# A change to a kernel

A Trainium2 kernel in raw Bass. Each change is traced through the code before it is run; then its result is given, and at the end why.

## The inputs

From the reference program:

~~~python
kernel_name = 'mk_vit_tower_d1_tok_img1024_r4_7b8331'
~~~

The reference program's inputs, by name, type and shape:

~~~text
x: float32 [8, 512, 256, 4]
L0_tok_weight: float32 [256, 4]
L0_tok_weighted_sum: float32 [256, 256]
L0_attn_qkv_w: float32 [768, 256]
L0_attn_qkv_b: float32 [768]
L0_attn_out_w: float32 [256, 256]
L0_attn_out_b: float32 [256]
L0_ffn_Wg: float32 [256, 8]
L0_ffn_bg: float32 [8]
L0_ffn_W1: float32 [8, 256, 1024]
L0_ffn_b1: float32 [8, 1024]
L0_ffn_W2: float32 [8, 1024, 256]
L0_ffn_b2: float32 [8, 256]
~~~

## The kernel

This version passes the check below. Parts that the changes do not touch are left out, as marked.

~~~python
from contextlib import ExitStack
import concourse.bass as bass
from concourse import mybir
F32 = mybir.dt.float32
F32R = mybir.dt.float32r
F16 = mybir.dt.float16
I32 = mybir.dt.int32
ALU = mybir.AluOpType
ACT = mybir.ActivationFunctionType
AX = mybir.AxisListType
P = 128
BATCHES = 8
TOKENS = 512
TT = TOKENS // P
D = 256
DK = D // P
TAPS = 4
XK = D * TAPS // P
HEADS = 16
HD = D // HEADS
GROUPS = HEADS // 4
QKV = 3 * D
EXPERTS = 8
HIDDEN = 1024
HM = HIDDEN // P
CHUNKS = EXPERTS * HM
LAG = 3
HBUFS = 4
UNITS = GROUPS * TT
LN_EPS = 1e-5
NORM_EPS = 1e-12
SCORE_SCALE = HD ** -0.5
ONE_BITS = 127 << 23
EXPONENT = 0x7F800000
RSQRT_GUESS = 0x5F3759DF
TOP = 2.0 ** 14
FLOOR = 2.0 ** -40
def attention_order(alone=False):
    steps = []
    for t in range(TT):
        steps += [(MIX[t - 1] - 0.05 if t else 0.3, "split", t), (MIX[t], "mix", t),
                  (9.0 + 1.5 * t, "ln1_turn", t), (10.55 + 1.5 * t, "qkv", t), (10.6 + 1.5 * t, "rotate", t),
                  (17.1 + 1.5 * t, "unit", t), (18.6 + 1.5 * t, "stack", t), (20 + 1.5 * t, "qk_turn", t)]
    steps += [(6.8, "ln1", 0), (13.65, "qk_norm", 0), (15.8, "qk_norm", 1)]
    if alone:
        order = ["ln1_turn 0", "ln1_turn 1", "qkv 0", "rotate 0", "ln1_turn 2", "qkv 1", "rotate 1", "qk_norm 0",
                 "unit 0", "ln1_turn 3", "qkv 2", "stack 0", "rotate 2", "unit 1", "qkv 3", "qk_turn 0", "stack 1",
                 "rotate 3", "qk_norm 1", "qk_turn 1", "unit 2", "stack 2", "unit 3", "qk_turn 2", "stack 3",
                 "qk_turn 3"]
        places = {name: 8 + 0.1 * k for k, name in enumerate(order)}
        steps = [(places.get(f"{stage} {n}", at), stage, n) for at, stage, n in steps]
    first = 25.6
    for n in range(2 * UNITS):
        steps += [(first + PACE * n, "scores", n), (first + PACE * (n + 0.8), "halves", n)]
    for u in range(UNITS):
        steps.append((first + PACE * (2 * u + 3) + 0.1, "weigh", u))
    for g in range(GROUPS):
        steps += [(first + PACE * (8 * (g + 1) + 1) + 0.15, "out_copy", g),
                  (first + PACE * (8 * (g + 1) + 3) + 0.2, "out_turn", g)]
    tail = first + PACE * (2 * UNITS + 4) + 1
    for t in range(TT):
        steps += [(tail + t, "att_turn", t), (tail + t + 1.1, "project", t), (tail + 7.6 + 0.8 * t, "ln2_turn", t),
                  (tail + 8.5 + 0.8 * t, "logits", t)]
    steps += [(tail + 5.2, "ln2", 0), (tail + 11.2, "gates", 0), (tail + 12.7, "gates_turn", 0),
              (tail + 13.7, "bias2", 0)]
    steps.sort(key=lambda s: s[0])
    return steps
PACE = 0.66
MIX = [2.1, 3.5, 4.9, 6.3]
PIECES = 4
def bodies():
# ... lines 72 to 80 left out
    def merge(waiting, hand, done=0):
        waiting, order = sorted(waiting, key=lambda s: s[0]), []
        for c in range(CHUNKS + LAG):
            if c < CHUNKS:
                if c >= done:
                    order.append(("f1", c))
                if c == HM // 2:
                    order.append(("hand_acc", 0))
                while waiting and waiting[0][0] < c + 0.5:
                    order.append(waiting.pop(0)[1:])
            else:
                while waiting:
                    order.append(waiting.pop(0)[1:])
                if hand and c == CHUNKS:
                    order.append(("hand_x", 0))
            if c >= LAG:
                order.append(("f2", c - LAG))
                if (c - LAG) % HM == HM - 1:
                    order.append(("acc", (c - LAG) // HM))
            while waiting and waiting[0][0] < c + 1:
                order.append(waiting.pop(0)[1:])
        return order
# ... lines 103 to 107 left out
               ("logits", TT - 1): [("hand_x", 0), ("f1", 0)],
               ("gates", 0): [("f1", 1)]}
    first = [("mix_weights", 0)]
    for step in attention_order(alone=True):
        first += [step[1:]] + between.get(step[1:], [])
    return first, merge(attention + prep, True, done=2), merge(attention, True), merge([], False)
def exps_first(order):
    order = list(order)
    for k in range(len(order) - 1):
        if order[k][0] == "f1" and order[k + 1][0] == "scores":
            order[k], order[k + 1] = order[k + 1], order[k]
    return order
class Signal:
    def __init__(self, sem, per_batch):
        self.sem, self.per_batch = sem, per_batch
    def at(self, batch, count):
        return batch * self.per_batch + count
def wait(eng, signal, batch, count):
    value = signal.at(batch, count)
    if not (isinstance(value, int) and value <= 0):
        eng.wait_ge(signal.sem, value)
class Chain:
    def __init__(self, sem):
        self.sem, self.per_batch, self.count = sem, None, 0
    def start(self, batch):
        if self.count:
            self.per_batch = self.count
        self.batch, self.count = batch, 0
    def link(self, eng, ins):
        ins.then_inc(self.sem, 1)
        self.count += 1
        base = 0 if self.per_batch is None else self.batch * self.per_batch
        eng.wait_ge(self.sem, base + self.count)
def build(nc, x_t, mix_w, mix_sum_t, qkv_w_t, qkv_b, out_w_t, out_b, gate_w, gate_b, w1, b1_t, w2, b2,
          rope_cos, rope_sin, unit, out):
    first_order, second_order, merged, last_order = bodies()
    w1_parts = nc.dram_tensor("w1_parts", [EXPERTS, P, 2, DK, HIDDEN], F16, kind="Internal").ap()
    w2_parts = nc.dram_tensor("w2_parts", [EXPERTS, P, 2, HM, D], F16, kind="Internal").ap()
    with ExitStack() as ctx:
        def sb(name, shape, dt=F32):
            return ctx.enter_context(nc.sbuf_tensor(name, shape, dt))
        def bank(name):
            return ctx.enter_context(nc.psum_tensor(name, [P, 512], F32))
        def two_banks(name):
            return ctx.enter_context(nc.psum_tensor(name, [P, 2, 512], F32))
        def sem(name):
            return ctx.enter_context(nc.semaphore(name))
        def signal(name, per_batch):
            return Signal(sem(name), per_batch)
# ... lines 157 to 161 left out
        qkvb = sb("qkvb", [P, QKV])
# ... lines 163 to 170 left out
        unscale = sb("unscale", [P, EXPERTS])
        raw = sb("raw", [P, 4096])
        w1s = [sb(f"w1s{i}", [P, 2, DK, HIDDEN], F16) for i in range(2)]
        w2s = [sb(f"w2s{i}", [P, 2, HM, D], F16) for i in range(2)]
# ... lines 175 to 179 left out
        qk = sb("qk", [P, TT, 2 * D])
# ... lines 181 to 183 left out
        qt = sb("qt", [P, HEADS // 2, TOKENS], F16)
        kt = sb("kt", [P, HEADS // 2, TOKENS], F16)
        v1 = sb("v1", [P, 2, TT, HEADS, 2, HD], F16)
        probs = [sb(f"probs{i}", [P, 4, TOKENS]) for i in range(2)]
        halves = [p[:].rearrange("p j t -> p (j t)").bitcast(F16).rearrange("p (s j t) -> p s j t", s=2, j=4)
                  for p in probs]
        exps = [qk[:, 2 * i:2 * i + 2, :] for i in range(2)]
        xh = sb("xh", [P, XK, P], F32R)
        xl = sb("xl", [P, XK, P], F32R)
        units_at = probs[1]
        squares = probs[0][:, 0, :]
        osb = tmp_b
        att = normed
        stats = sb("stats", [P, TT, 2, 3])
# ... lines 198 to 200 left out
        ss = sb("ss", [P, TT, 2 * HEADS])
# ... lines 202 to 212 left out
        x16 = sb("x16", [P, 2, DK, TOKENS], F16)
        gwn = sb("gwn", [P, TT, EXPERTS])
        gw = sb("gw", [P, TT, EXPERTS])
        gs = sb("gs", [P, TT])
        accn = sb("accn", [P, TT, D])
        acc = sb("acc", [P, TT, D])
        h32 = [sb(f"h32_{i}", [P, TOKENS]) for i in range(2)]
# ... lines 220 to 234 left out
        bank_o = bank("bank_o")
# ... lines 236 to 254 left out
        scale_v = Chain(sem("scale_v"))
# ... lines 256 to 271 left out
        qkv_out = signal("qkv_out", 2 * TT)
        squared = signal("squared", TT)
        cosined = signal("cosined", TT)
        summed = signal("summed", TT)
# ... lines 276 to 279 left out
        qt_out = signal("qt_out", TT)
        kt_out = signal("kt_out", TT)
        scored = signal("scored", 4 * UNITS)
        exped = signal("exped", 2 * UNITS)
        halved = signal("halved", 2 * UNITS)
        weighed = signal("weighed", UNITS)
        o_out = signal("o_out", GROUPS)
# ... lines 287 to 302 left out
        gt_out = signal("gt_out", 1)
        b2_done = signal("b2_done", 2)
        att_v = Chain(sem("att_v"))
        accn_ready = signal("accn_ready", 2)
        handed_x = signal("handed_x", 1)
        handed_acc = signal("handed_acc", 2)
        z_ready = signal("z_ready", CHUNKS)
        h_hi = signal("h_hi", 2 * CHUNKS)
        h_lo = signal("h_lo", CHUNKS)
        f2_done = signal("f2_done", CHUNKS)
        gate_unscaled = signal("gate_unscaled", EXPERTS)
        acc_done = signal("acc_done", EXPERTS * TT)
        stored = signal("stored", 32)
        block = ctx.enter_context(nc.Block())
        def score_banks(n, alone):
            return both_h if alone and n % 2 else both_s
        def qkv_banks(t, alone):
            return bank_h if alone and t % 2 else bank_s
        def qk_turn_bank(a, alone):
            return (bank_f if alone else bank_s)[a][:, :].bitcast(F16).rearrange("p (h t) -> p h t", t=P)
        def stack_slots(t, a):
            high, low = ((stack[:, 0, :, 0:4:2, :], stack[:, 0, :, 1:4:2, :]) if a == 0 else
                         (stack[:, 1, :, 0:2, :], stack[:, 1, :, 2:4, :]))
            values = units_at[:, t % 2, a * D:(a + 1) * D].rearrange("p (h d) -> p h d", d=HD)
            return high, low, values.unsqueeze(2).broadcast_to([P, HEADS, 2, HD])
        def piece(p, part):
            half, quarter = divmod(p % PIECES, PIECES // 2)
            w = (w2s if half else w1s)[p // PIECES % 2]
            cut = slice(1024 * quarter, 1024 * (quarter + 1))
            return (w[:, part].rearrange("p k n -> p (k n)")[:, cut],
                    raw[:, 2048 * half:2048 * (half + 1)][:, cut], scl[:, half:half + 1])
        def run(eng, steps):
            def ordered(steps_):
                return exps_first(steps_) if eng is nc.scalar else steps_
            for stage, n in first_order:
                steps(stage, n, 0 if stage == "f1" else None, 0)
            for stage, n in ordered(second_order):
                steps(stage, n, 0, 1)
            with eng.Fori(1, BATCHES - 1) as i:
                for stage, n in ordered(merged):
                    steps(stage, n, i, i + 1)
            for stage, n in last_order:
                steps(stage, n, BATCHES - 1, None)
# ... lines 346 to 353 left out
        def make_mix(eng, half):
            rows = made.rearrange("p (k o) -> p k o", o=D)
            eng.wait_ge(mix_in[0], 32)
            if half:
                eng.wait_ge(mix_in[1], 16)
            for k in range(XK)[half_x[half]]:
                ins = eng.tensor_tensor(rows[:, k, :], sums[:, k % DK, :], taps[:, k // DK, :], ALU.mult)
            ins.then_inc(mix_made[half], 1)
        @block.sync
        def _(sp):
            def load_x(b, tiles):
                for t in tiles:
                    wait(sp, x_lo, b, 2 * (t - 1))
                    wait(sp, x_hi, b, 2 * (t - 1))
                    sp.dma_start(xraw[t % 2][:], x_t[b * TT + t]).then_inc(x_in[t % 2].sem, 16)
# ... lines 369 to 383 left out
            def load_raw(e):
                if e:
                    sp.wait_ge(parts_lo, PIECES * (e - 1) + PIECES // 2)
                else:
                    sp.wait_ge(set_lo, 4)
                sp.dma_start(raw[:, 0:2048].rearrange("p (k n) -> p k n", k=DK),
                             w1[e].rearrange("(k p) n -> p k n", p=P)).then_inc(raw_in[0], 16)
                if e:
                    sp.wait_ge(parts_lo, PIECES * e)
                sp.dma_start(raw[:, 2048:4096].rearrange("p (k n) -> p k n", k=HM),
                             w2[e].rearrange("(k p) n -> p k n", p=P)).then_inc(raw_in[1], 16)
            def store_parts(e):
                sp.wait_ge(parts_hi, PIECES * (e + 1))
                sp.wait_ge(parts_lo, PIECES * (e + 1))
                sp.dma_start(w1_parts[e], w1s[e % 2][:]).then_inc(parts_out[e % 2], 16)
                sp.dma_start(w2_parts[e], w2s[e % 2][:]).then_inc(parts_out[e % 2], 16)
            def load_expert(b, e):
                s = e % 2
                wait(sp, z_ready, b, HM * (e - 1))
                sp.dma_start(w1s[s][:], w1_parts[e]).then_inc(w1_in[s].sem, 16)
                wait(sp, f2_done, b, HM * (e - 1))
                sp.dma_start(w2s[s][:], w2_parts[e]).then_inc(w2_in[s].sem, 16)
            def store(b):
                for half in range(2):
                    tiles = slice(TT // 2 * half, TT // 2 * (half + 1))
                    wait(sp, acc_done, b, EXPERTS * TT - TT // 2 * (1 - half))
                    sp.dma_start(out[b].rearrange("(t p) d -> p t d", p=P)[:, tiles], acc[:, tiles])\
                      .then_inc(stored.sem, 16)
# ... lines 412 to 428 left out
            def body(b, more, far):
                if more:
                    load_x(b + 1, [2, 3])
                for e in range(2, EXPERTS):
                    load_expert(b, e)
                if far:
                    load_x(b + 2, [0, 1])
                if more:
                    load_expert(b + 1, 0)
                    load_expert(b + 1, 1)
                store(b)
# ... lines 440 to 445 left out
        def _(pool):
            def steps(stage, n, fb, ab):
# ... lines 448 to 452 left out
                elif stage == "rotate":
                    wait(pool, qkv_out, ab, 2 * n + 1)
                    wait(pool, summed, ab, n)
                    wait(pool, b2_done, ab, 0)
                    pool.tensor_tensor(tmp_a[:].rearrange("p (h d) -> p h d", d=HD),
                                       qk[:, n, :].rearrange("p (h d) -> p h d", d=HD),
                                       cos[:, n, :].unsqueeze(1).broadcast_to([P, 2 * HEADS, HD]), ALU.mult)\
                        .then_inc(cosined.sem, 1)
                elif stage == "projections":
                    pool.wait_ge(v_max, 1)
                    pool.partition_all_reduce(vmxr[:], vmx[:], P, bass.bass_isa.ReduceOp.max).then_inc(v_max_all, 1)
                elif stage == "reduce":
                    pool.wait_ge(maxima, 3 * (n + 1))
                    if n:
                        pool.wait_ge(scales, n)
                    pool.partition_all_reduce(mxr[:], mx[:], P, bass.bass_isa.ReduceOp.max).then_inc(maxima_all, 1)
                elif stage == "qkv" and n == TT - 1:
                    wait(pool, ln1_out, ab, TT)
                    pool.tensor_tensor(resid[:], resid[:], outb[:].unsqueeze(1).broadcast_to([P, TT, D]),
                                       ALU.add).then_inc(resid_biased.sem, 1)
            make_mix(pool, 1)
            pool.memset(v1[:, 0, :, :, 1, :], 1.0)
            pool.memset(v1[:, 1, :, :, 1, :], 0.0).then_inc(pool_consts, 1)
            pool.wait_ge(consts_in, 16 * 9)
            pool.tensor_copy(ident16[:], ident[:]).then_inc(pool_consts, 1)
            run(pool, steps)
        @block.scalar
        def _(act):
            def copy(out_ap, in_ap):
                return act.activation(out_ap, in_ap, ACT.Copy)
            def take_turned(t, a, b, alone):
                dst, done = ((qt, qt_out), (kt, kt_out))[a]
                wait(act, stack_turned, b, 2 * t + a + 1)
                wait(act, scored, b, 0)
                copy(dst[:, :, t * P:(t + 1) * P], qk_turn_bank(a, alone)).then_inc(done.sem, 1)
            def split_x(b, t):
                wait(act, x_in[t % 2], b, 16 * (t // 2 + 1))
                for half in range(2):
                    wait(act, x_used, b, 2 * (t - 1) + half + 1)
                    copy(xh[:, half_x[half]], xraw[t % 2][:, half_x[half]]).then_inc(x_hi.sem, 1)
            def steps(stage, n, fb, ab):
# ... lines 494 to 507 left out
                    copy(turned_h[:, n % 2], tile_ps[n % 2]).then_inc(ln1_hi.sem, 1)
                elif stage == "rotate":
                    wait(act, qkv_out, ab, 2 * n + 1)
                    wait(act, summed, ab, n)
                    wait(act, weighed, ab, 0)
                    act.activation(squares, qk[:, n, :], ACT.Square).then_inc(squared.sem, 1)
                elif stage == "stack":
                    wait(act, qk_unit, ab, n + 1)
                    for a in range(2):
                        wait(act, stack_turned, ab, 2 * (n - 1) + a + 1)
                        high, _, unit_qk = stack_slots(n, a)
                        copy(high, unit_qk).then_inc(stack_hi.sem, 1)
                        if n:
                            take_turned(n - 1, a, ab, fb is None)
                elif stage == "qk_turn" and n == TT - 1:
                    for a in range(2):
                        take_turned(n, a, ab, fb is None)
                elif stage == "scores":
                    wait(act, scored, ab, 2 * n + 2)
                    wait(act, qk_unit, ab, TT)
                    wait(act, halved, ab, n - 1)
                    act.activation(exps[n % 2], score_banks(n, fb is None)[:, :, :], ACT.Exp, scale=SCORE_SCALE)\
                       .then_inc(exped.sem, 1)
                elif stage == "out_copy":
                    wait(act, weighed, ab, 4 * (n + 1))
                    wait(act, o_turned, ab, n)
                    copy(osb[:], bank_o[:, :]).then_inc(o_out.sem, 1)
                elif stage == "att_turn":
                    wait(act, att_turned, ab, n + 1)
# ... lines 537 to 548 left out
                elif stage == "gates":
                    wait(act, logit, ab, 1)
                    act.activation(eg[:], lg[:], ACT.Exp, scale=-1.0).then_inc(gexp.sem, 1)
                elif stage == "gates_turn":
                    wait(act, gturned, ab, 1)
                    copy(wt, bank_m[0:EXPERTS, :]).then_inc(gt_out.sem, 1)
                elif stage == "f1":
# ... lines 556 to 558 left out
                    act.activation(h32[n % 2][:], bank_h[n % 2][:, :], ACT.Relu,
                                   bias=b1s[:, e, m:m + 1]).then_inc(h_hi.sem, 1)
                    wait(act, f2_done, fb, n - HBUFS + 1)
                    act.activation(hh[n % HBUFS][:], bank_h[n % 2][:, :], ACT.Relu,
                                   bias=b1s[:, e, m:m + 1]).then_inc(h_hi.sem, 1)
                elif stage == "parts" and n >= PIECES:
                    e, p = divmod(n, PIECES)
                    act.wait_ge(scales, e + 1)
                    if e >= 2 and p == 0:
                        act.wait_ge(parts_out[e % 2], 32 * (e // 2))
                        wait(act, z_ready, 0, HM * (e - 1))
                    if e >= 2 and p == PIECES // 2:
                        wait(act, f2_done, 0, HM * (e - 1))
                    high, cut, scale = piece(n, 0)
                    act.activation(high, cut, ACT.Copy, scale=scale).then_inc(parts_hi, 1)
            run(act, steps)
        @block.tensor
        def _(pe):
            def parts(out_ap, high, low, w, lo_w, start=True, stop=True):
                n = len(high)
                for k in range(n):
                    pe.matmul(out_ap, high[k], w[k], start=start and k == 0, stop=False, skip_group_check=True)
                    pe.matmul(out_ap, high[k], lo_w[k], start=False, stop=False, skip_group_check=True)
                    last = pe.matmul(out_ap, low[k], w[k], start=False, stop=stop and k == n - 1,
                                     skip_group_check=True)
                return last
            def turn(signal_, t, source):
                for k in range(DK):
                    last = pe.transpose(tile_ps[t % 2][:, k, :], source(k), ident[:])
                last.then_inc(signal_.sem, 1)
            def steps(stage, n, fb, ab):
# ... lines 590 to 632 left out
                elif stage == "qk_turn":
                    if fb is not None:
                        wait(pe, qkv_out, ab, 2 * TT)
                    if n == 0 and fb is None:
                        pe.wait_ge(pool_consts, 2)
                    for a in range(2):
# ... lines 639 to 641 left out
                        for h in range(HEADS // 2):
                            last = pe.transpose(turned[:, h, :],
                                                stack[:, a, 2 * h:2 * h + 2, :, :].rearrange("p h s d -> p (h s d)"),
                                                ident16[:])
                        last.then_inc(stack_turned.sem, 1)
                elif stage == "scores":
                    (g, tile), half = divmod(n // 2, TT), n % 2
                    if n == 0:
                        wait(pe, qt_out, ab, TT)
                        wait(pe, kt_out, ab, TT)
                        wait(pe, qkv_out, ab, 2 * TT)
                    wait(pe, exped, ab, n - (1 if fb is None else 0))
                    for j in range(2):
                        h = 4 * g + 2 * half + j
                        lo = 64 * j
                        pe.matmul(score_banks(n, fb is None)[:, j, :], kt[lo:lo + 64, h // 2, tile * P:(tile + 1) * P],
                                  qt[lo:lo + 64, h // 2, :], start=True, stop=True).then_inc(scored.sem, 1)
                elif stage == "weigh":
                    g, tile = divmod(n, TT)
                    wait(pe, halved, ab, 2 * (n + 1))
                    if n == 0:
                        wait(pe, qkv_out, ab, 2 * TT)
                        wait(pe, ln1_lo, ab, TT)
                    if tile == 0:
                        wait(pe, o_out, ab, g)
                    for vp, pp in ((0, 0), (1, 0), (0, 1)):
                        for j in range(4):
                            h = 4 * g + j
                            last = pe.matmul(bank_o[32 * j:32 * j + 32, :],
                                             v1[:, vp, tile, h, :, :].rearrange("p s d -> p (s d)"),
                                             halves[n % 2][:, pp, j, :], start=(tile == 0 and vp + pp == 0),
                                             stop=(tile == TT - 1 and pp == 1), skip_group_check=True)
                    last.then_inc(weighed.sem, 1)
                elif stage == "out_turn":
                    wait(pe, o_out, ab, n + 1)
                    wait(pe, att_out, ab, n)
                    wait(pe, ln1_lo, ab, TT)
                    for t in range(TT):
                        last = pe.transpose(turn_ps[:, t, :], osb[:, t * P:(t + 1) * P], ident[:])
                    last.then_inc(o_turned.sem, 1)
                elif stage == "att_turn":
                    wait(pe, att_out, ab, GROUPS)
# ... lines 684 to 688 left out
                elif stage == "project":
                    wait(pe, att_hi, ab, n + 1)
                    wait(pe, att_lo, ab, n + 1)
                    wait(pe, exped, ab, 2 * UNITS)
                    wait(pe, h2_out, ab, n - 1)
                    last = parts(bank_s[n % 2][:, 0:D], [turned_h[:, n % 2, k, :] for k in range(DK)],
                                 [turned_l[:, n % 2, k, :] for k in range(DK)], [outw[:, 0, k, :] for k in range(DK)],
                                 [outw[:, 1, k, :] for k in range(DK)])
                    last.then_inc(projected.sem, 1)
                elif stage == "ln2_turn":
                    wait(pe, ln2_out, ab, n + 1)
# ... lines 700 to 703 left out
                elif stage == "logits":
# ... lines 705 to 707 left out
                    for k in range(DK):
                        last = pe.matmul(bank_s[0][:, n * EXPERTS:(n + 1) * EXPERTS], wide[:, n % 2, k, :], gatew[:, k, :],
                                         start=(k == 0), stop=(k == DK - 1), skip_group_check=True)
                    last.then_inc(gated.sem, 1)
                elif stage == "gates_turn":
                    wait(pe, gweight, ab, 1)
# ... lines 714 to 741 left out
                elif stage == "f2":
                    e, m = divmod(n, HM)
                    wait(pe, h_lo, fb, n + 1)
                    if m == 0 and isinstance(fb, int) and fb == 0:
                        pe.wait_ge(parts_lo, PIECES * (e + 1))
                    elif m == 0:
                        wait(pe, w2_in[e % 2], fb - 1, 16 * (e // 2 + 1))
# ... lines 749 to 756 left out
                        pe.matmul(o, high, w[:, 1, m, :], start=False, stop=False, skip_group_check=True)
                        last = pe.matmul(o, low, w[:, 0, m, :], start=False, stop=(m == HM - 1),
                                         skip_group_check=True)
                    last.then_inc(f2_done.sem, 1)
            run(pe, steps)
        @block.vector
        def _(dve):
            def rsqrt(v, cut):
                a, b, c = y1[:, cut], y2[:, cut], y3[:, cut]
                att_v.link(dve, dve.tensor_scalar(b.bitcast(I32), v.bitcast(I32), 1, None,
                                                  ALU.logical_shift_right))
                att_v.link(dve, dve.tensor_scalar(a.bitcast(I32), b.bitcast(I32), -1.0, float(RSQRT_GUESS),
                                                  ALU.mult, ALU.add))
                for _ in range(3):
                    att_v.link(dve, dve.scalar_tensor_tensor(b, a, -0.5, a, ALU.mult, ALU.mult))
                    att_v.link(dve, dve.tensor_tensor(c, b, v, ALU.mult))
                    att_v.link(dve, dve.scalar_tensor_tensor(a, c, 1.5, a, ALU.add, ALU.mult))
            def norm_scale(b):
                dve.tensor_tensor(gap[:], stats[:, :, 0, 1], stats[:, :, 1, 1], ALU.subtract)
                dve.tensor_tensor(mean[:], stats[:, :, 0, 1], stats[:, :, 1, 1], ALU.add)
                att_v.link(dve, dve.tensor_tensor(var[:], stats[:, :, 0, 2], stats[:, :, 1, 2], ALU.add))
                dve.tensor_scalar(mean[:], mean[:], 0.5, None, ALU.mult)
                att_v.link(dve, dve.scalar_tensor_tensor(gap[:], gap[:], 0.25, gap[:], ALU.mult, ALU.mult))
                att_v.link(dve, dve.scalar_tensor_tensor(var[:], var[:], 1.0 / D, gap[:], ALU.mult, ALU.add))
                att_v.link(dve, dve.tensor_scalar(var[:], var[:], LN_EPS, None, ALU.add))
                rsqrt(var[:], slice(0, TT))
            def steps(stage, n, fb, ab):
                if stage == "split":
                    if n == 0:
                        att_v.start(ab)
                    wait(dve, x_in[n % 2], ab, 16 * (n // 2 + 1))
                    for half in range(2):
                        wait(dve, x_hi, ab, 2 * n + half + 1)
                        wait(dve, x_used, ab, 2 * (n - 1) + half + 1)
# ... lines 791 to 799 left out
                elif stage == "projections":
                    scale_values()
                    for w, cut in ((qkvw, raw_qkv), (outw, raw_out)):
                        high, low = (w[:, part].rearrange("p k n -> p (k n)") for part in range(2))
                        dve.wait_ge(set_hi, 3 if w is qkvw else 4)
                        dve.tensor_tensor(low, cut, high.bitcast(F32), ALU.subtract).then_inc(set_lo, 1)
                elif stage == "mix":
                    wait(dve, x_used, ab, 2 * (n + 1))
# ... lines 808 to 826 left out
                elif stage == "qkv":
                    wait(dve, qkv_done, ab, n + 1)
                    if n == 0:
                        wait(dve, weighed, ab, 0)
                    at_qk, at_v = qkv_banks(n, fb is None)
                    dve.tensor_tensor(qk[:, n, :], at_qk[:, :], qkvb[:, 0:2 * D], ALU.add).then_inc(qkv_out.sem, 1)
                    values = tmp_b[:, 0:D]
                    wait(dve, summed, ab, n)
                    att_v.link(dve, dve.tensor_tensor(values, at_v[:, 0:D], qkvb[:, 2 * D:QKV], ALU.add))
                    values = values.rearrange("p (h d) -> p h d", d=HD)
                    att_v.link(dve, dve.tensor_copy(v1[:, 0, n, :, 0, :], values))
                    dve.tensor_tensor(v1[:, 1, n, :, 0, :], values, v1[:, 0, n, :, 0, :], ALU.subtract)\
                       .then_inc(qkv_out.sem, 1)
                elif stage == "rotate":
                    row = qk[:, n, :]
                    wait(dve, qkv_out, ab, 2 * n + 2)
                    pairs = row.rearrange("p (h f two) -> p h f two", f=HD // 2, two=2)
                    swapped = tmp_b[:].rearrange("p (h f two) -> p h f two", f=HD // 2, two=2)
# ... lines 845 to 849 left out
                    wait(dve, cosined, ab, n + 1)
                    wait(dve, squared, ab, n + 1)
                    dve.tensor_tensor(row, tmp_a[:], tmp_b[:], ALU.add)
                    dve.tensor_reduce(ss[:, n, :], squares.rearrange("p (h d) -> p h d", d=HD), AX.X, ALU.add)\
                       .then_inc(summed.sem, 1)
                elif stage == "qk_norm":
                    wait(dve, summed, ab, TT // 2 * (n + 1))
                    cut = slice(n * TT * HEADS, (n + 1) * TT * HEADS)
                    flat = ss[:].rearrange("p t h -> p (t h)")[:, cut]
                    att_v.link(dve, dve.tensor_scalar(flat, flat, NORM_EPS * NORM_EPS, None, ALU.max))
                    rsqrt(flat, cut)
                elif stage == "unit":
                    wait(dve, weighed, ab, 0)
                    scale = y1[:, n * 2 * HEADS:(n + 1) * 2 * HEADS].unsqueeze(2)\
                        .broadcast_to([P, 2 * HEADS, HD])
# ... lines 865 to 867 left out
                elif stage == "stack":
                    wait(dve, qk_unit, ab, n + 1)
                    for a in range(2):
                        high, low, unit_qk = stack_slots(n, a)
                        wait(dve, stack_hi, ab, 2 * n + a + 1)
                        wait(dve, stack_turned, ab, 2 * (n - 1) + a + 1)
                        dve.tensor_tensor(low, unit_qk, high, ALU.subtract).then_inc(stack_ready.sem, 1)
                elif stage == "halves":
                    u, half = divmod(n, 2)
                    high, low = (halves[u % 2][:, part, 2 * half:2 * half + 2, :] for part in range(2))
                    wait(dve, exped, ab, n + 1)
                    if half == 0:
                        wait(dve, weighed, ab, u - 1)
                    att_v.link(dve, dve.tensor_copy(high, exps[n % 2]))
                    dve.tensor_tensor(low, exps[n % 2], high, ALU.subtract).then_inc(halved.sem, 1)
                elif stage == "out_turn":
                    wait(dve, o_turned, ab, n + 1)
# ... lines 885 to 917 left out
                elif stage == "gates":
# ... lines 919 to 929 left out
                    wait(dve, gweight, ab, 1)
                    dve.tensor_copy(gwn[:], wg[:]).then_inc(accn_ready.sem, 1)
                elif stage == "bias2":
                    wait(dve, b2_done, ab, 2)
# ... lines 934 to 942 left out
                elif stage == "hand_acc":
                    wait(dve, stored, fb, 0)
                    wait(dve, acc_done, fb, 0)
                    wait(dve, accn_ready, fb, 2)
                    dve.tensor_copy(gw[:], gwn[:]).then_inc(handed_acc.sem, 1)
                    dve.tensor_copy(acc[:], accn[:]).then_inc(handed_acc.sem, 1)
                elif stage == "acc":
                    wait(dve, f2_done, fb, HM * (n + 1))
                    wait(dve, handed_acc, fb, 2)
                    wait(dve, acc_done, fb, TT * n)
                    dve.tensor_scalar(gs[:], gw[:, :, n], unscale[:, n:n + 1], None, ALU.mult)\
                       .then_inc(gate_unscaled.sem, 1)
                    wait(dve, gate_unscaled, fb, n + 1)
                    for t in range(TT):
                        dve.scalar_tensor_tensor(acc[:, t, :], bank_f[t // 2][:, t % 2 * D:(t % 2 + 1) * D],
                                                 gs[:, t:t + 1], acc[:, t, :], ALU.mult, ALU.add)\
                           .then_inc(acc_done.sem, 1)
                elif stage == "maxima":
                    e, second = divmod(n, 2)
# ... lines 962 to 967 left out
                    dve.tensor_reduce(mx[:, second:second + 1], raw[:, 2048 * second:2048 * (second + 1)], AX.X,
                                      ALU.max, apply_absolute_value=True).then_inc(maxima, 1)
                elif stage == "scales":
                    make_scales(n)
                elif stage == "parts":
                    high, _, _ = piece(n, 0)
                    low, cut, scale = piece(n, 1)
                    if n < PIECES:
                        dve.tensor_scalar(high, cut, scale, None, ALU.mult).then_inc(parts_hi, 1)
                    dve.wait_ge(parts_hi, n + 1)
                    dve.scalar_tensor_tensor(low, cut, scale, high, ALU.mult, ALU.subtract).then_inc(parts_lo, 1)
# ... lines 979 to 1018 left out
_OUTS = [((8, 512, 256), "float32")]
def _rope_tables(np):
    pos = np.arange(TOKENS, dtype=np.float32)
    half = HD // 2
    inv = (np.float32(1.0) / np.power(np.float32(2500), np.arange(half, dtype=np.float32) / np.float32(half)))
    theta = (pos[:, None] * inv.astype(np.float32)[None, :]).astype(np.float32)
    s, c = np.sin(theta), np.cos(theta)
    cos = np.repeat(c, 2, axis=1)
    sin = np.stack([-s, s], axis=-1).reshape(TOKENS, HD)
    return [np.ascontiguousarray(a.reshape(TT, P, HD).transpose(1, 0, 2)).astype(np.float32) for a in (cos, sin)]
def kernel(**inputs):
# ... lines 1030 to 1056 left out
    for name, a in laid.items():
        a = _np.ascontiguousarray(a)
        arrays[f"in_{name}_dram"] = a
        args.append(nc.dram_tensor(f"in_{name}_dram", a.shape, _mybir.dt.from_np(a.dtype), kind="ExternalInput").ap())
    for n, (shape, dtype) in enumerate(_OUTS):
        dt = _mybir.dt.from_np(_np.dtype(dtype))
        args.append(nc.dram_tensor(f"out_{n}_dram", shape, dt, kind="ExternalOutput").ap())
# ... lines 1064 to 1068 left out
~~~

## The check

Each version is built for the chip and then run in the instruction-level simulator with its race detector on. The run must end, and the outputs must be finite and agree with the reference within bounds. A version can fail by a data race, a semaphore race, a deadlock, NaN or inf, wrong values, a read of memory that it has not written, or a refusal by the build. The simulator fills memory that was never written with NaN and refuses most reads of bytes that still belong to an earlier tile.

## Change 1, to the kernel above

~~~diff
--- before.py
+++ after.py
@@ -41,7 +41,7 @@
         steps += [(MIX[t - 1] - 0.05 if t else 0.3, "split", t), (MIX[t], "mix", t),
                   (9.0 + 1.5 * t, "ln1_turn", t), (10.55 + 1.5 * t, "qkv", t), (10.6 + 1.5 * t, "rotate", t),
                   (17.1 + 1.5 * t, "unit", t), (18.6 + 1.5 * t, "stack", t), (20 + 1.5 * t, "qk_turn", t)]
-    steps += [(6.8, "ln1", 0), (13.65, "qk_norm", 0), (15.8, "qk_norm", 1)]
+    steps += [(6.8, "ln1", 0), (14.7, "qk_norm", 0), (19.2, "qk_norm", 1)]
     if alone:
         order = ["ln1_turn 0", "ln1_turn 1", "qkv 0", "rotate 0", "ln1_turn 2", "qkv 1", "rotate 1", "qk_norm 0",
                  "unit 0", "ln1_turn 3", "qkv 2", "stack 0", "rotate 2", "unit 1", "qkv 3", "qk_turn 0", "stack 1",
@@ -108,7 +108,7 @@
                ("logits", TT - 1): [("hand_x", 0), ("f1", 0)],
                ("gates", 0): [("f1", 1)]}
     first = [("mix_weights", 0)]
-    for step in attention_order(alone=True):
+    for step in [s for s in attention_order(alone=True) if s[1] != "halves"]:
         first += [step[1:]] + between.get(step[1:], [])
     return first, merge(attention + prep, True, done=2), merge(attention, True), merge([], False)
 def exps_first(order):
@@ -184,6 +184,8 @@
         qt = sb("qt", [P, HEADS // 2, TOKENS], F16)
         kt = sb("kt", [P, HEADS // 2, TOKENS], F16)
         v1 = sb("v1", [P, 2, TT, HEADS, 2, HD], F16)
+        v_first = w2s[1][:].rearrange("p s k d -> p (s k d)").bitcast(F32)\
+            .rearrange("p (t h s d) -> p t h s d", t=TT, h=HEADS, s=2)
         probs = [sb(f"probs{i}", [P, 4, TOKENS]) for i in range(2)]
         halves = [p[:].rearrange("p j t -> p (j t)").bitcast(F16).rearrange("p (s j t) -> p s j t", s=2, j=4)
                   for p in probs]
@@ -191,7 +193,7 @@
         xh = sb("xh", [P, XK, P], F32R)
         xl = sb("xl", [P, XK, P], F32R)
         units_at = probs[1]
-        squares = probs[0][:, 0, :]
+        squares = [probs[0][:, t, :] for t in range(TT)]
         osb = tmp_b
         att = normed
         stats = sb("stats", [P, TT, 2, 3])
@@ -213,7 +215,6 @@
         x16 = sb("x16", [P, 2, DK, TOKENS], F16)
         gwn = sb("gwn", [P, TT, EXPERTS])
         gw = sb("gw", [P, TT, EXPERTS])
-        gs = sb("gs", [P, TT])
         accn = sb("accn", [P, TT, D])
         acc = sb("acc", [P, TT, D])
         h32 = [sb(f"h32_{i}", [P, TOKENS]) for i in range(2)]
@@ -280,7 +281,7 @@
         qt_out = signal("qt_out", TT)
         kt_out = signal("kt_out", TT)
         scored = signal("scored", 4 * UNITS)
-        exped = signal("exped", 2 * UNITS)
+        exped = signal("exped", 4 * UNITS)
         halved = signal("halved", 2 * UNITS)
         weighed = signal("weighed", UNITS)
         o_out = signal("o_out", GROUPS)
@@ -303,6 +304,7 @@
         gt_out = signal("gt_out", 1)
         b2_done = signal("b2_done", 2)
         att_v = Chain(sem("att_v"))
+        half_v = Chain(sem("half_v"))
         accn_ready = signal("accn_ready", 2)
         handed_x = signal("handed_x", 1)
         handed_acc = signal("handed_acc", 2)
@@ -310,12 +312,14 @@
         h_hi = signal("h_hi", 2 * CHUNKS)
         h_lo = signal("h_lo", CHUNKS)
         f2_done = signal("f2_done", CHUNKS)
-        gate_unscaled = signal("gate_unscaled", EXPERTS)
+        f2_half = signal("f2_half", EXPERTS)
         acc_done = signal("acc_done", EXPERTS * TT)
         stored = signal("stored", 32)
         block = ctx.enter_context(nc.Block())
         def score_banks(n, alone):
             return both_h if alone and n % 2 else both_s
+        def first_batch(fb):
+            return fb is None
         def qkv_banks(t, alone):
             return bank_h if alone and t % 2 else bank_s
         def qk_turn_bank(a, alone):
@@ -471,6 +475,7 @@
                     pool.tensor_tensor(resid[:], resid[:], outb[:].unsqueeze(1).broadcast_to([P, TT, D]),
                                        ALU.add).then_inc(resid_biased.sem, 1)
             make_mix(pool, 1)
+            pool.memset(v_first[:, :, :, 1, :], 1.0)
             pool.memset(v1[:, 0, :, :, 1, :], 1.0)
             pool.memset(v1[:, 1, :, :, 1, :], 0.0).then_inc(pool_consts, 1)
             pool.wait_ge(consts_in, 16 * 9)
@@ -508,9 +513,8 @@
                     copy(turned_h[:, n % 2], tile_ps[n % 2]).then_inc(ln1_hi.sem, 1)
                 elif stage == "rotate":
                     wait(act, qkv_out, ab, 2 * n + 1)
-                    wait(act, summed, ab, n)
                     wait(act, weighed, ab, 0)
-                    act.activation(squares, qk[:, n, :], ACT.Square).then_inc(squared.sem, 1)
+                    act.activation(squares[n], qk[:, n, :], ACT.Square).then_inc(squared.sem, 1)
                 elif stage == "stack":
                     wait(act, qk_unit, ab, n + 1)
                     for a in range(2):
@@ -523,11 +527,24 @@
                     for a in range(2):
                         take_turned(n, a, ab, fb is None)
                 elif stage == "scores":
+                    u, half = divmod(n, 2)
+                    if first_batch(fb):
+                        if half == 0:
+                            wait(act, weighed, ab, u - 1)
+                        for j in range(2):
+                            wait(act, scored, ab, 2 * n + j + 1)
+                            act.activation(probs[u % 2][:, 2 * half + j, :], score_banks(n, True)[:, j, :], ACT.Exp,
+                                           scale=SCORE_SCALE).then_inc(exped.sem, 1)
+                        return
                     wait(act, scored, ab, 2 * n + 2)
                     wait(act, qk_unit, ab, TT)
-                    wait(act, halved, ab, n - 1)
+                    wait(act, halved, ab - 1, n - 1)
                     act.activation(exps[n % 2], score_banks(n, fb is None)[:, :, :], ACT.Exp, scale=SCORE_SCALE)\
                        .then_inc(exped.sem, 1)
+                    if half == 0:
+                        wait(act, weighed, ab, u - 1)
+                    act.activation(halves[u % 2][:, 0, 2 * half:2 * half + 2, :], score_banks(n, fb is None)[:, :, :],
+                                   ACT.Exp, scale=SCORE_SCALE).then_inc(exped.sem, 1)
                 elif stage == "out_copy":
                     wait(act, weighed, ab, 4 * (n + 1))
                     wait(act, o_turned, ab, n)
@@ -564,6 +581,8 @@
                 elif stage == "parts" and n >= PIECES:
                     e, p = divmod(n, PIECES)
                     act.wait_ge(scales, e + 1)
+                    if e == 1 and p == PIECES // 2:
+                        wait(act, weighed, 0, UNITS)
                     if e >= 2 and p == 0:
                         act.wait_ge(parts_out[e % 2], 32 * (e // 2))
                         wait(act, z_ready, 0, HM * (e - 1))
@@ -650,20 +669,34 @@
                         wait(pe, qt_out, ab, TT)
                         wait(pe, kt_out, ab, TT)
                         wait(pe, qkv_out, ab, 2 * TT)
-                    wait(pe, exped, ab, n - (1 if fb is None else 0))
+                    if not first_batch(fb):
+                        wait(pe, exped, ab, 2 * n)
                     for j in range(2):
+                        if first_batch(fb):
+                            wait(pe, exped, ab, 2 * n + j - 3)
                         h = 4 * g + 2 * half + j
                         lo = 64 * j
                         pe.matmul(score_banks(n, fb is None)[:, j, :], kt[lo:lo + 64, h // 2, tile * P:(tile + 1) * P],
                                   qt[lo:lo + 64, h // 2, :], start=True, stop=True).then_inc(scored.sem, 1)
                 elif stage == "weigh":
                     g, tile = divmod(n, TT)
-                    wait(pe, halved, ab, 2 * (n + 1))
+                    if first_batch(fb):
+                        wait(pe, exped, ab, 4 * (n + 1))
+                    else:
+                        wait(pe, halved, ab - 1, 2 * (n + 1))
                     if n == 0:
                         wait(pe, qkv_out, ab, 2 * TT)
                         wait(pe, ln1_lo, ab, TT)
                     if tile == 0:
                         wait(pe, o_out, ab, g)
+                    if first_batch(fb):
+                        for j in range(4):
+                            last = pe.matmul(bank_o[32 * j:32 * j + 32, :],
+                                             v_first[:, tile, 4 * g + j, :, :].rearrange("p s d -> p (s d)"),
+                                             probs[n % 2][:, j, :], start=(tile == 0), stop=(tile == TT - 1),
+                                             skip_group_check=True)
+                        last.then_inc(weighed.sem, 1)
+                        return
                     for vp, pp in ((0, 0), (1, 0), (0, 1)):
                         for j in range(4):
                             h = 4 * g + j
@@ -689,7 +722,7 @@
                 elif stage == "project":
                     wait(pe, att_hi, ab, n + 1)
                     wait(pe, att_lo, ab, n + 1)
-                    wait(pe, exped, ab, 2 * UNITS)
+                    wait(pe, exped, ab, 4 * UNITS)
                     wait(pe, h2_out, ab, n - 1)
                     last = parts(bank_s[n % 2][:, 0:D], [turned_h[:, n % 2, k, :] for k in range(DK)],
                                  [turned_l[:, n % 2, k, :] for k in range(DK)], [outw[:, 0, k, :] for k in range(DK)],
@@ -757,6 +790,8 @@
                         pe.matmul(o, high, w[:, 1, m, :], start=False, stop=False, skip_group_check=True)
                         last = pe.matmul(o, low, w[:, 0, m, :], start=False, stop=(m == HM - 1),
                                          skip_group_check=True)
+                        if m == HM - 1 and t == TT // 2 - 1:
+                            last.then_inc(f2_half.sem, 1)
                     last.then_inc(f2_done.sem, 1)
             run(pe, steps)
         @block.vector
@@ -784,6 +819,8 @@
                 if stage == "split":
                     if n == 0:
                         att_v.start(ab)
+                        if not first_batch(fb):
+                            half_v.start(ab - 1)
                     wait(dve, x_in[n % 2], ab, 16 * (n // 2 + 1))
                     for half in range(2):
                         wait(dve, x_hi, ab, 2 * n + half + 1)
@@ -830,11 +867,16 @@
                         wait(dve, weighed, ab, 0)
                     at_qk, at_v = qkv_banks(n, fb is None)
                     dve.tensor_tensor(qk[:, n, :], at_qk[:, :], qkvb[:, 0:2 * D], ALU.add).then_inc(qkv_out.sem, 1)
+                    if first_batch(fb):
+                        dve.tensor_tensor(v_first[:, n, :, 0, :], at_v[:, 0:D].rearrange("p (h d) -> p h d", d=HD),
+                                          qkvb[:, 2 * D:QKV].rearrange("p (h d) -> p h d", d=HD), ALU.add)\
+                           .then_inc(qkv_out.sem, 1)
+                        return
                     values = tmp_b[:, 0:D]
                     wait(dve, summed, ab, n)
-                    att_v.link(dve, dve.tensor_tensor(values, at_v[:, 0:D], qkvb[:, 2 * D:QKV], ALU.add))
+                    half_v.link(dve, dve.tensor_tensor(values, at_v[:, 0:D], qkvb[:, 2 * D:QKV], ALU.add))
                     values = values.rearrange("p (h d) -> p h d", d=HD)
-                    att_v.link(dve, dve.tensor_copy(v1[:, 0, n, :, 0, :], values))
+                    half_v.link(dve, dve.tensor_copy(v1[:, 0, n, :, 0, :], values))
                     dve.tensor_tensor(v1[:, 1, n, :, 0, :], values, v1[:, 0, n, :, 0, :], ALU.subtract)\
                        .then_inc(qkv_out.sem, 1)
                 elif stage == "rotate":
@@ -850,7 +892,7 @@
                     wait(dve, cosined, ab, n + 1)
                     wait(dve, squared, ab, n + 1)
                     dve.tensor_tensor(row, tmp_a[:], tmp_b[:], ALU.add)
-                    dve.tensor_reduce(ss[:, n, :], squares.rearrange("p (h d) -> p h d", d=HD), AX.X, ALU.add)\
+                    dve.tensor_reduce(ss[:, n, :], squares[n].rearrange("p (h d) -> p h d", d=HD), AX.X, ALU.add)\
                        .then_inc(summed.sem, 1)
                 elif stage == "qk_norm":
                     wait(dve, summed, ab, TT // 2 * (n + 1))
@@ -875,10 +917,7 @@
                 elif stage == "halves":
                     u, half = divmod(n, 2)
                     high, low = (halves[u % 2][:, part, 2 * half:2 * half + 2, :] for part in range(2))
-                    wait(dve, exped, ab, n + 1)
-                    if half == 0:
-                        wait(dve, weighed, ab, u - 1)
-                    att_v.link(dve, dve.tensor_copy(high, exps[n % 2]))
+                    wait(dve, exped, ab, 2 * n + 2)
                     dve.tensor_tensor(low, exps[n % 2], high, ALU.subtract).then_inc(halved.sem, 1)
                 elif stage == "out_turn":
                     wait(dve, o_turned, ab, n + 1)
@@ -944,18 +983,25 @@
                     wait(dve, stored, fb, 0)
                     wait(dve, acc_done, fb, 0)
                     wait(dve, accn_ready, fb, 2)
-                    dve.tensor_copy(gw[:], gwn[:]).then_inc(handed_acc.sem, 1)
+                    if isinstance(fb, int) and fb == 0:
+                        dve.tensor_copy(gw[:], gwn[:]).then_inc(handed_acc.sem, 1)
+                    else:
+                        dve.tensor_tensor(gw[:], gwn[:], unscale[:].unsqueeze(1).broadcast_to([P, TT, EXPERTS]),
+                                          ALU.mult).then_inc(handed_acc.sem, 1)
                     dve.tensor_copy(acc[:], accn[:]).then_inc(handed_acc.sem, 1)
                 elif stage == "acc":
-                    wait(dve, f2_done, fb, HM * (n + 1))
                     wait(dve, handed_acc, fb, 2)
                     wait(dve, acc_done, fb, TT * n)
-                    dve.tensor_scalar(gs[:], gw[:, :, n], unscale[:, n:n + 1], None, ALU.mult)\
-                       .then_inc(gate_unscaled.sem, 1)
-                    wait(dve, gate_unscaled, fb, n + 1)
+                    if isinstance(fb, int) and fb == 0:
+                        scale_v.link(dve, dve.tensor_scalar(gw[:, :, n], gw[:, :, n], unscale[:, n:n + 1], None,
+                                                            ALU.mult))
                     for t in range(TT):
+                        if t == 0:
+                            wait(dve, f2_half, fb, n + 1)
+                        elif t == TT // 2:
+                            wait(dve, f2_done, fb, HM * (n + 1))
                         dve.scalar_tensor_tensor(acc[:, t, :], bank_f[t // 2][:, t % 2 * D:(t % 2 + 1) * D],
-                                                 gs[:, t:t + 1], acc[:, t, :], ALU.mult, ALU.add)\
+                                                 gw[:, t, n:n + 1], acc[:, t, :], ALU.mult, ALU.add)\
                            .then_inc(acc_done.sem, 1)
                 elif stage == "maxima":
                     e, second = divmod(n, 2)
~~~

### Trace

1. The diff, hunk by hunk.
 - `attention_order`: `qk_norm` 0 and 1 move to 14.7 and 19.2 in the non-alone order.
 - `bodies`: "halves" leaves `first_order` on every engine.
 - `v_first`: a F32 view of `w2s[1]`, `[P, 4, 16, 2, 16]`.
 - `squares` becomes four rows of `probs[0]`.
 - `gs` and `gate_unscaled` go. `half_v` and `f2_half` arrive. `exped` per batch goes from 32 to 64.
 - Pool: a memset of the ones in `v_first`.
 - ACT: `rotate` loses a `summed` wait; `scores` gets a first-batch form and a second Exp; `parts` waits on `weighed`.
 - PE: `scores`, `weigh` and `project` waits change, there is a F32 `weigh`, and `f2` increments `f2_half`.
 - DVE: `split`, `qkv`, `rotate`, `halves`, `hand_acc` and `acc` change.

2. `qk_norm` order. Does each norm still follow its sums and precede its users? Rotates sit at 10.6, 12.1, 13.6 and 15.1. Norm 0 at 14.7 waits `summed` 2, and norm 1 at 19.2 waits 4. Units 0 and 1 (17.1, 18.6) read `y1[0:64]`, which norm 0 writes; units 2 and 3 (20.1, 21.6) read `y1[64:128]`, after norm 1. The alone order overrides both places by name.

3. `v_first` size. `w2s[1]` holds 2·8·256·2 = 8192 bytes a partition; the view is 4·16·2·16·4 = 8192.
 - Writers: Pool writes s=1, DVE `qkv` writes s=0 in batch 0, on disjoint bytes. The memset has no increment, but the third memset carries `then_inc(pool_consts, 1)`. Each Q7 core handles its own 16 partitions in sequence, and PE waits `pool_consts` 2 in `qk_turn` 0 before any `weigh`.
 - Reader: `weigh` 0 waits `qkv_out` 8, the second increment of each tile being the `v_first` add.

4. Who overwrites `w2s[1]`? `piece` picks it for e=1, p=2 and 3. ACT's high part comes after `wait(act, weighed, 0, UNITS)`, that is 16, so all of batch 0's weighing is over. DVE's low part waits `parts_hi` 7 or more behind it. Could that ACT wait sit before ACT's own batch-0 scores and lock? The start of `between` and `prep` is left out, but expert-1 parts in `first_order` show in no printed line, and `second_order` receives `prep`. The definitions of `made`, `taps` and `sums` are also left out; no printed line places them in `w2s[1]`.

5. First-batch scores. PE matmul (n, j) writes bank j of `both_s` or `both_h` by n's parity; its former reader is Exp (n-2, j), number 2(n-2)+j+1 = 2n+j-3, which is exactly the wait. n=0 and 1 give values of at most 0; n=2, j=0 gives 1; n=31, j=1 gives 60. ACT waits `scored` 2n+j+1, one increment per matmul. The two j use different banks of `two_banks`, so Exp j=0 beside matmul j=1 does not collide.

6. `probs` reuse in batch 0. Exp of unit u waits `weighed` u-1, so unit u-2 is weighed. For u=0 and 1 the old contents are `squares` and `units_at`. `scored` descends from `qt_out` and `kt_out` 4, which descend from `stack_ready`, `qk_unit` and `summed`; every reader is finished. Reading `weigh` n waits `exped` 4(n+1): units 0, 7, 15 need 4, 32, 64, and each unit has four increments.

7. Is the F32 weigh legal? Stationary `[128, 32]` F32, moving `[128, 512]` F32, output 32 partitions at 32j of one bank. `start` at tile 0 clears per quadrant, as the Trainium skill's PSUM page states for `first_mm`, so the four j groups do not clear each other. `stop` at tile 3.

8. Deadlock in batch 0? ACT scores 2u needs `weigh` u-2, which PE issues at PACE(2u-1)+0.1, before its scores 2u. `weigh` u needs Exp 2u+1, whose matmul is issued at 2u+1 against 2u+3. `out_copy` g at 8g+9+0.15 follows `weigh` 4g+3 at 8g+9+0.1, and `weigh` 4g+4 at 8g+11 waits `o_out` g+1. No cycle.

9. Later batches. Each score index now has two increments: 64 a batch, as declared. PE waits `exped` 2n, so both Exp reads of n-1 are over before `both_s` is rewritten. `exps[n % 2]` needs halves n-2 over: `halved` n-1 is that count. `halved` starts at batch 1, and every printed wait uses `ab - 1`: ab=1, n=31 waits 30; ab=2, n=0 gives 31. `weigh` n of ab=1 waits 2(n+1).

10. DVE `halves` lost its `weighed` wait and the copy link. `high` now comes from ACT, whose second Exp for n=2u follows `weighed` u-1, and DVE waits `exped` 2n+2, which includes that Exp. The low write inherits the order. For half 1 ACT already passed the same wait. The order check of step 8 also holds with `exps_first`: the swap only puts a score ahead of an adjacent f1, and PE's matmul for f1 c does not need ACT's f1 c.

11. Chains. `start` takes the last batch's count as `per_batch`, so does batch 0 have as many `att_v` links as batch 1? The qkv links moved to `half_v` and the halves link is gone, so printed links match in both. `half_v`: batch 1 calls `start(0)` with count 0, base 0, 8 links; the loop calls `start(i)`, `per_batch` 8, base 8 at i=1. That agrees with 8 actual increments.

12. `squares`. Dropping ACT's `summed` wait is harmless if rows differ, and `squares[n]` differ. `weighed, ab, 0` clears the last batch's readers, and `weigh` had waited for `halved`.

13. `acc`. `f2_half` fires on the last matmul of t=1 at m=7; tiles 0 and 1 are in `bank_f[0]`. The tensor page says MATMULs complete in program order, so the partial sums of `bank_f[0]` are final. PE then writes `bank_f[1]`, another bank. `f2_done` 8(n+1) precedes t=2. The opening of PE's t loop is left out. Eight `f2_half` a batch match EXPERTS.

14. Gates. With fb=0, `gw` is copied and each column is scaled in place under `scale_v.link`, which waits before the read. Batches 1 to 7 multiply all columns at `hand_acc` once, behind `acc_done`; `acc` waits `handed_acc` 2. No double scaling. `scale_v` keeps `per_batch` None in the printed lines, so its base stays 0 within unrolled code. `make_scales` is left out.

15. Other `exped` users. `project` waits 64 and comes before the f1 matmuls on `bank_h`, so those banks are drained.

16. Forecast. No printed line yields a fault. The riskiest access is `v_first` inside `w2s[1]`; `wait(act, weighed, 0, UNITS)` closes its end and `qkv_out` its beginning. What remains is the unseen placement of parts and mix buffers. A pass is expected.

Verdict before the run: it passes the check (chance of passing: 83 in 100).

### Result

The version passed the check. It also gave the right result on a Trainium2 chip.

## Why change 1 passed

A near version deadlocked:

~~~text
DeadlockException: Deadlock detected!
simulate(): machine quiescent with 7 timeline(s) still parked — deadlock:
  Core 0: DVE waits for an instruction of its own.
  The program has branches, so an instruction said to be still to come may never run.
  Core 0: DVE is stuck at I-11198 (TensorScalarPtr, kernel.py:812): att_v (Sem171) is 145 and must be >= 153. DVE I-11192 (TensorTensor, kernel.py:811) adds 1 on each pass of its loop, and DVE is stuck in that loop at I-11198; 75 more instructions would add to it.
[cut]
~~~

From that version to this one:

~~~diff
--- before.py
+++ after.py
@@ -305,4 +305,5 @@
         b2_done = signal("b2_done", 2)
         att_v = Chain(sem("att_v"))
+        half_v = Chain(sem("half_v"))
         accn_ready = signal("accn_ready", 2)
         handed_x = signal("handed_x", 1)
@@ -819,4 +820,6 @@
                     if n == 0:
                         att_v.start(ab)
+                        if not first_batch(fb):
+                            half_v.start(ab - 1)
                     wait(dve, x_in[n % 2], ab, 16 * (n // 2 + 1))
                     for half in range(2):
@@ -872,7 +875,7 @@
                     values = tmp_b[:, 0:D]
                     wait(dve, summed, ab, n)
-                    att_v.link(dve, dve.tensor_tensor(values, at_v[:, 0:D], qkvb[:, 2 * D:QKV], ALU.add))
+                    half_v.link(dve, dve.tensor_tensor(values, at_v[:, 0:D], qkvb[:, 2 * D:QKV], ALU.add))
                     values = values.rearrange("p (h d) -> p h d", d=HD)
-                    att_v.link(dve, dve.tensor_copy(v1[:, 0, n, :, 0, :], values))
+                    half_v.link(dve, dve.tensor_copy(v1[:, 0, n, :, 0, :], values))
                     dve.tensor_tensor(v1[:, 1, n, :, 0, :], values, v1[:, 0, n, :, 0, :], ALU.subtract)\
                        .then_inc(qkv_out.sem, 1)
~~~

The place most likely to break is the `Chain` count. `start` does `self.per_batch = self.count`, and `link` waits for `base + self.count` with `base` equal to `self.batch * self.per_batch`, so every batch must make as many links as the one whose count was kept. The code decides this.

In batch 0 the new `qkv` branch ends at `return` and makes no link. Later batches make two a tile, 8 in all. The version holds because those eight go to `half_v.link(`, started with `half_v.start(ab - 1)` under `if not first_batch(fb):`. Batch 1 is then its batch 0, and the loop's first base, at i=1, is 8, the number already made. `att_v` keeps equal counts.

The near version left the eight on `att_v`. With 68 links in batch 0 and 76 in batch 1, `att_v` stood at 144 when the loop began, while the base was 2 × 76 = 152. The first link raised it to 145 and waited for 153, the message's numbers. Its "75 more instructions" are the loop's other links. DVE sat behind its own wait. The 68 and 76 are derived from the message; some links stand on lines left out. That deadlock is from the simulator; on a chip it is not run.

The trace in hindsight. Step 11 decided it: it asks whether batch 0 has as many `att_v` links as batch 1, and finds 8 `half_v` links and base 8 at i=1. The near version's message confirms that this was the danger.

Step 12 is false for batch 1: "`weigh` had waited for `halved`". Before batch 1 comes batch 0, whose `weigh` waits `exped` 4(n+1) and which signals no `halved`. The order it claims still holds, through `weighed`.

Step 10 asserts that "PE's matmul for f1 c does not need ACT's f1 c" on lines left out. Steps 4, 13 and 14 also lean on left-out lines, as they say. The pass settles their open doubts for the check, among them where parts and mix buffers lie, and the chip's right result speaks for that run.

To carry over. When one batch of a kernel takes a different path, count the links that each batch makes on every chain whose base is batch times a stored count, and check that a chain skipped in the first batch is numbered from the batch in which it begins.
